# A change to a kernel

A Trainium2 kernel in raw Bass. Each change is traced through the code before it is run; then its result is given, and at the end why.

## The inputs

From the reference program:

~~~python
kernel_name = 'mk_seq_postln_d1_jaxref_r4_3b8f8a'
~~~

The reference program's inputs, by name, type and shape:

~~~text
L0_attn_hidden_states: float32 [8, 512, 512]
L0_attn_in_proj_w: float32 [2048, 512]
L0_attn_conv_w: float32 [1024, 4]
L0_attn_conv_b: float32 [1024]
L0_attn_x_proj_w: float32 [64, 1024]
L0_attn_dt_proj_w: float32 [1024, 32]
L0_attn_dt_proj_b: float32 [1024]
L0_attn_A_log: float32 [1024, 16]
L0_attn_D: float32 [1024]
L0_attn_out_proj_w: float32 [512, 1024]
L0_ffn_gate_w: float32 [8, 512]
L0_ffn_expert_w: float32 [8, 512, 512]
L0_ffn_expert_b: float32 [8, 512]
~~~

## The kernel

This version passes the check below. Parts that the changes do not touch are left out, as marked.

~~~python
from contextlib import ExitStack
import concourse.bass as bass
from concourse import mybir
ALU = mybir.AluOpType
ACT = mybir.ActivationFunctionType
F32 = mybir.dt.float32
U32 = mybir.dt.uint32
I32 = mybir.dt.int32
AX = mybir.AxisListType
P = 128
NB = 8
L = 512
DM = 512
DI = 2 * DM
NS = 16
RANK = DM // 16
TAPS = 4
NE = 8
TOP = 2
KD = DM // P
ND = DI // P
NT = L // P
KX = RANK + 2 * NS
HALF = DI // DM
EPS = 1e-5
# ... lines 26 to 83 stand in the diff
def block_of(piece):
    name = piece[0]
    if name == "z":
        return ("Wz", piece[1]), piece[2] == NT - 1
    if name == "out":
        return ("Wo", piece[1]), piece[2] == NT - 1
# ... lines 90 to 102 stand in the diff
        return k % 2, self.bank_base + k // 2 + 1
    def weights(self, block):
        s, k = self.seg.place[block]
        return s, self.w_base[s] + (k + 1)
# ... lines 107 to 122 stand in the diff
            return ctx.enter_context(nc.sbuf_tensor(name, shape, dt))
        def sem(name):
            return ctx.enter_context(nc.semaphore(name))
# ... lines 126 to 133 stand in the diff
        ones = sb("ones", [P, P])
        ramp = sb("ramp", [P, 2 * NE + NT])
        cw = sb("cw", [P, ND, TAPS])
        cb = sb("cb", [P, ND])
        dtb = sb("dtb", [P, ND])
        dskip = sb("dskip", [P, ND])
# ... lines 140 to 152 stand in the diff
        Ct = [sb(f"Ct{s}", [P, NT, NS]) for s in range(2)]
        y = [sb(f"y{s}", [P, NT, DI]) for s in range(2)]
        zs = [sb(f"zs{s}", [P, DM]) for s in range(2)]
        tokT = sb("tokT", [P, KD, L])
        res = sb("res", [P, NT, DM])
# ... lines 158 to 166 left out
        hits = sb("hits", [P, NT, NE])
        gap = sb("gap", [P, NT])
        eg = sb("eg", [P, NT])
        den = sb("den", [P, NT])
# ... lines 171 to 177 stand in the diff
        begin = sb("begin", [P, NE])
        row = sb("row", [P, NT, NE])
        hit_row = sb("hit_row", [P, NT, TOP, NE])
        place = sb("place", [P, NT, TOP], U32)
# ... lines 182 to 188 stand in the diff
        b_dram = nc.dram_tensor("b_scratch", (NB, NS, L), F32).ap()
        xs_dram = nc.dram_tensor("sorted_tokens", (TILES * P, DM), F32).ap()
        ys_dram = nc.dram_tensor("sorted_results", (TILES * P, DM), F32).ap()
        const_in = sem("const_in")
# ... lines 193 to 204 stand in the diff
        b_loaded = pair("b_loaded")
        sp_step = sem("sp_step")
        sp_ready = sem("sp_ready")
        delta_ready = sem("delta_ready")
        u_ready = sem("u_ready")
        exp_done = sem("exp_done")
        dbu_done = sem("dbu_done")
# ... lines 212 to 217 stand in the diff
        lnv_ready = sem("lnv_ready")
        rstd_ready = sem("rstd_ready")
        x1_ready = sem("x1_ready")
        route_step = sem("route_step")
        gap_ready = sem("gap_ready")
        eg_ready = sem("eg_ready")
        wt_ready = sem("wt_ready")
        hits_ready = sem("hits_ready")
        place_ready = sem("place_ready")
        owner_ready = sem("owner_ready")
# ... lines 228 to 234 stand in the diff
        out_stored = sem("out_stored")
        seen, seen_sp, seen_pool = sem("seen"), sem("seen_sp"), sem("seen_pool")
        def tok(t):
            return slice(t * P, (t + 1) * P)
        def block_src(block):
# ... lines 240 to 245 left out
            elif kind == "Wo":
                src = w_outT[cols, :]
            else:
                src = w_expT[h]
            return src.rearrange("(k p) n -> p k n", p=P)
        NCONST = 12
# ... lines 252 to 262 stand in the diff
                             (dskip[:, :], D.rearrange("(k p) -> p k", p=P)),
                             (negA[:, :, :], A_log.rearrange("(k p) n -> p k n", p=P))):
                with nc.allow_non_contiguous_dma(reason="small constants"):
                    sync.dma_start(dst, src).then_inc(const_in, 16)
            for s in range(2):
# ... lines 268 to 278 stand in the diff
                s = w.weights(("We", k))[0]
                sync.dma_start(wslot[s][:, :, :], block_src(("We", e))).then_inc(w_loaded[s], 16)
            def load_tokens(k):
                s = k % 2
                sync.dma_start(zs[s][:, :], xs_dram[k * P:(k + 1) * P, :]).then_inc(xs_in[s], 16)
# ... lines 284 to 295 stand in the diff
                elif name == "xproj":
                    s, v = w.bank(x)
                    sync.wait_ge(bank_taken[s], v)
                    sync.dma_start(b_dram[w.p], xdbl[RANK:RANK + NS, :]).then_inc(b_stored, 16)
# ... lines 300 to 324 left out
                elif used_up:
                    s, v = w.bank(x)
                    for after in w.seg.after[block]:
                        if after[0] != "We":
                            sync.wait_ge(bank_full[s], v)
                            slot = w.seg.place[block][0]
                            sync.dma_start(wslot[slot][:, :, :], block_src(after)).then_inc(w_loaded[slot], 16)
                        elif after[1] >= 2:
                            sync.wait_ge(bank_full[s], v)
                            load_expert(w, after[1])
# ... lines 335 to 355 stand in the diff
            def accumulate(dst, lhs, rhs, n):
                for k in range(n):
                    mm = nc.tensor.matmul(dst, lhs(k), rhs(k), start=(k == 0), stop=(k == n - 1))
                return mm
            def states(G, n, t, first):
                s = t % 2
                if t == 0:
                    pe.wait_ge(scan_done, G * ND + ND)
                if not (first and n == 0 and t < 2):
                    pe.wait_ge(acc_done, G * NT + (t - 1))
                for j in range(ND):
                    mm = nc.tensor.transpose(hTp[s][:, j * P:(j + 1) * P], hst[n % 2][:, j, tok(t)], ident[:, :])
                mm.then_inc(hT_done, 1)
            def piece(w, x):
# ... lines 370 to 374 left out
                if not (isinstance(v, int) and v == 1):
                    pe.wait_ge(bank_taken[s], v - 1)
                block, used_up = block_of(x)
                if block:
                    slot_w, loads = w.weights(block)
# ... lines 380 to 392 stand in the diff
                    for t in range(NT):
                        mm = nc.tensor.matmul(ps[:, t * NS:(t + 1) * NS], xdbl[0:KX, tok(t)], ident[0:KX, RANK + NS:KX], start=True, stop=True)
                elif name == "yinit":
                    j = x[1]
                    pe.wait_ge(xd_ready, w.p * ND + (j + 1))
                    for t in range(NT):
# ... lines 399 to 410 stand in the diff
                    for k in range(KD):
                        mm = nc.tensor.transpose(ps[:, tok(k)], zs[t % 2][:, tok(k)], ident[:, :])
                elif name == "out":
                    h, t = x[1], x[2]
                    sy, vy = w.bank(("yT", h, t))
                    pe.wait_ge(bank_taken[sy], vy)
# ... lines 417 to 428 left out
                elif name == "wT":
                    pe.wait_ge(wt_ready, w.e + 1)
                    for t in range(NT):
                        mm = nc.tensor.matmul(ps[0:NE, tok(t)], wt[:, t, :], ident[:, :], start=True, stop=True)
                elif name == "bias":
# ... lines 434 to 440 stand in the diff
                        mm = nc.tensor.matmul(ps[:, 0:NE], ones[:, :], hits[:, t, :], start=(t == 0), stop=(t == NT - 1))
                elif name == "rank":
                    for t in range(NT):
                        for i in range(t + 1):
                            mm = nc.tensor.matmul(ps[:, t * NE:(t + 1) * NE], (before if i == t else ones)[:, :], hits[:, i, :],
                                                  start=(i == 0), stop=(i == t))
                elif name == "xsT":
# ... lines 448 to 450 left out
                    for i in range(KD):
                        mm = nc.tensor.transpose(ps[:, tok(i)], zs[slot][:, tok(i)], ident[:, :])
                elif name == "moe":
                    k = x[1]
                    sx, vx = w.bank(("xsT", k))
                    pe.wait_ge(bank_taken[sx], vx)
# ... lines 457 to 527 stand in the diff
                        act.wait_ge(yg_done, w.e * (HALF * NT) + HALF * NT)
                    nc.scalar.activation(y[1 - w.odd][:, :, j * P:(j + 1) * P], ps[:, :].rearrange("p (t d) -> p t d", t=NT),
                                         ACT.Copy).then_inc(bank_taken[s], 1)
                    if j + 2 < ND:
                        skip_term(w, j + 2)
                elif name == "dt":
                    j, a = x[1], side[x[1] % 2]
# ... lines 535 to 552 stand in the diff
                elif name == "ln1":
                    rsqrt(w, 0)
                elif name == "ln2":
                    rsqrt(w, 1)
                elif name == "gate":
# ... lines 558 to 641 stand in the diff
            def norm(w, base, t):
                dve.wait_ge(rstd_ready, w.e * 2 + (base + 1))
                return nc.vector.tensor_scalar(res[:, t, :], res[:, t, :], mv[:, t, 0:1], rstd[:, t:t + 1], ALU.subtract, ALU.mult)
            def stats(w, base, t):
                nc.vector.bn_stats(st[:, t, :], res[:, t, :]).then_inc(st_done, 1)
# ... lines 647 to 651 left out
            def piece(w, x):
                name = x[0]
                if name in ("Ct", "out", "gate", "bias"):
                    s, v = w.bank(x)
                    ps = bank[s]
                    dve.wait_ge(bank_full[s], v)
                if name == "x":
                    j = x[1]
                    s, v = w.bank(x)
                    dve.wait_ge(bank_taken[s], v)
# ... lines 662 to 678 stand in the diff
                        dve.wait_ge(res_in, w.e * 16 + 16)
                    if h:
                        so, vo = w.bank(("out", 0, t))
                        dve.wait_ge(bank_taken[so], vo)
                    nc.vector.tensor_tensor(res[:, t, :], ps[:, :], res[:, t, :], ALU.add).then_inc(bank_taken[s], 1)
# ... lines 684 to 756 left out
                elif name == "combine":
# ... lines 758 to 761 left out
                    for c in range(TOP):
                        if c:
                            dve.wait_ge(combined, w.e * (TOP * NT) + (TOP * t + c + 1))
                        nc.vector.scalar_tensor_tensor(res[:, t, :], choices(t)[c], mix[:, t, c:c + 1], res[:, t, :],
                                                       ALU.mult, ALU.add).then_inc(combined, 1)
                    dve.wait_ge(combined, w.e * (TOP * NT) + (TOP * (t + 1) + 1))
                    stats(w, 1, t)
                elif name == "ln2":
                    aggregate(w, 1)
                elif name == "ln2x":
# ... lines 772 to 781 stand in the diff
                            dve.wait_ge(dbu_done, w.b * (NS * ND) + tile)
# ... lines 783 to 801 stand in the diff
    import concourse.bacc as bacc
    from concourse.bass_utils import run_bass_kernel_spmd
    def arr(name):
# ... lines 805 to 832 left out
~~~

## The check

Each version is built for the chip and then run in the instruction-level simulator with its race detector on. The run must end, and the outputs must be finite and agree with the reference within bounds. A version can fail by a data race, a semaphore race, a deadlock, NaN or inf, wrong values, a read of memory that it has not written, or a refusal by the build. The simulator fills memory that was never written with NaN and refuses most reads of bytes that still belong to an earlier tile.

## Change 1, to the kernel above

~~~diff
--- before.py
+++ after.py
@@ -26,58 +26,59 @@
 TILES = (TOP * L + NE * (P - 1)) // P
 FORI = 3
 USES_BANK = ("z", "yT", "out", "x1T", "gate", "count", "rank", "wT", "bias", "xsT", "moe", "x", "xproj", "Ct", "yinit", "dt")
-def half_pieces(h):
-    z, yt, out = ([(name, h, t) for t in range(NT)] for name in ("z", "yT", "out"))
-    return [z[0], z[1], yt[0], z[2], yt[1], z[3], out[0], yt[2], out[1], yt[3], out[2], out[3]]
-def each(name, n):
-    return [(name, j) for j in range(n)]
-X, YINIT, DT = each("x", ND), each("yinit", ND), each("dt", ND)
-X1T, BIAS, GATHER, COMBINE = each("x1T", NT), each("bias", NT), each("gather", NT), each("combine", NT)
-XST, MOE = each("xsT", TILES), each("moe", TILES)
-EPI_HEAD = [("load_res",)] + half_pieces(0) + half_pieces(1)
-EXPERTS = [XST[0]] + sum([[XST[k + 1], MOE[k]] for k in range(TILES - 1)], []) + [MOE[TILES - 1]]
-SORT = [("count",), ("rank",), ("place",), ("scatter",)]
-END = COMBINE + [("ln2",), ("ln2x",), ("store",)]
-PRO = [("load_hidT",)] + X + [("xsilu",), ("xproj",), ("Ct",)] + YINIT
-EPI = EPI_HEAD + [("ln1",), ("ln1x",)] + X1T + [("gate",)] + SORT + [("load_E",), ("route",), ("wT",)] \
-    + EXPERTS[:6] + BIAS + EXPERTS[6:] + GATHER
-FULL = EPI_HEAD + [("load_hidT",), ("ln1",)] + X[0:2] + [("ln1x",), X[2]] + X1T + [X[3], ("gate",), X[4]] + SORT \
-    + [X[5], ("route",), X[6], ("wT",), X[7], ("load_E",), ("xsilu",)] + BIAS + EXPERTS[:8] + [("xproj",)] + EXPERTS[8:14] \
-    + [("Ct",)] + EXPERTS[14:] + YINIT[:4] + GATHER + YINIT[4:]
-STEPS = NS * NT
-COST = {"z": 34, "x": 34, "out": 34, "moe": 34, "yT": 5, "x1T": 5, "xsT": 5, "yinit": 7, "xproj": 69, "bias": 9, "gather": 5}
-def spread(pieces, with_pro, with_epi):
-    first, last = 2, STEPS - NT
-    total = sum(COST.get(x[0], 3) for x in pieces)
-    steps, done = [[] for _ in range(STEPS)], 0
-    for x in pieces:
-        steps[first + done * (last - first) // total].append(x)
-        done += COST.get(x[0], 3)
-    for q in range(NT):
-        if with_pro:
-            steps[last + q] += DT[2 * q:2 * q + 2]
-        if with_epi:
-            steps[last + q] += END[2 * q:2 * q + 2]
-    return steps
+QUARTERS = ND // 2
+STEPS = NS * QUARTERS
+PRO = [(15, ("load_hx",)), (29, ("load_hz",)), (33, ("xproj",)), (36, ("Ct",))]
+EPI = [(0, ("load_res",)), (20, ("ln1",)), (20, ("ln1x",)), (25, ("gate",)), (27, ("count",)), (27, ("rank",)), (27, ("place",)),
+       (28, ("route",)), (30, ("wT",)), (31, ("load_E",)), (62, ("ln2",)), (63, ("ln2x",)), (63, ("store",))]
+for j in range(ND):
+    at = 17 + 8 * j // 5
+    PRO += [(at + 3, ("sig", j)), (at, ("x", j)), (36 + j, ("yinit", j)), (44 + 8 * j // 5, ("dt", j))]
+for h in range(HALF):
+    for t in range(NT):
+        at = 2 * (h * NT + t)
+        EPI += [(at, ("z", h, t)), (at + 3, ("yT", h, t)), (at + 5, ("out", h, t))]
+for t in range(NT):
+    EPI += [(22 + t // 2, ("x1T", t)), (28 + t // 2, ("scatter", t)), (46 + 3 * t, ("bias", t)), (59 + t // 2, ("gather", t)),
+            (61 + t // 2, ("combine", t))]
+for k in range(TILES):
+    at = 35 + 3 * k // 2
+    EPI += [(at - 2, ("xsT", k)), (at, ("moe", k))]
+ORDER = ("sig", "yT", "xsT", "x1T", "Ct", "yinit", "count", "rank", "place", "z", "x", "out", "moe", "combine", "ln1", "ln2")
+def in_order(pieces):
+    return sorted(pieces, key=lambda x: (x[0], ORDER.index(x[1][0]) if x[1][0] in ORDER else len(ORDER)))
+LAG = {
+    "act": {"sig": 0, "xproj": 2, "gate": 2, "ln2": 1},
+    "dve": {"x": 2, "z": 2, "combine": 0, "ln1": 0, "ln2": 0, "ln2x": 0},
+    "pool": {"gather": 0, "dt": 2},
+}
+DEFAULT_LAG = {"pe": 0, "sp": 0, "act": 1, "dve": 1, "pool": 1}
 class Segment:
-    def __init__(self, steps, blocks, next_blocks):
+    def __init__(self, pieces, blocks, next_blocks, steps=STEPS):
+        self.pieces = in_order(pieces)
         self.steps = steps
-        flat = [x for s in steps for x in s]
-        self.use = {x: k for k, x in enumerate(x for x in flat if x[0] in USES_BANK)}
+        self.use = {x: k for k, x in enumerate(x for _, x in self.pieces if x[0] in USES_BANK)}
         self.blocks = blocks
         self.place = {x: (s, k) for s in range(2) for k, x in enumerate(blocks[s])}
         self.after = {x: (blocks[s] + next_blocks[s:s + 1])[k + 1:k + 2] for x, (s, k) in self.place.items()}
+    def parts(self, engine):
+        if not self.steps:
+            return [[x for _, x in self.pieces]]
+        steps = [[] for _ in range(self.steps)]
+        for at, x in self.pieces:
+            steps[min(self.steps - 1, at + LAG.get(engine, {}).get(x[0], DEFAULT_LAG[engine]))].append(x)
+        return steps
 def slots(*parts):
     return [sum([p[s] for p in parts], []) for s in range(2)]
 W_ZO = [[("Wz", 0), ("Wz", 1)], [("Wo", 0), ("Wo", 1)]]
 W_X = [[("Wx", 0)], [("Wx", 1)]]
 W_E = [[("We", k) for k in range(1, TILES, 2)], [("We", k) for k in range(0, TILES, 2)]]
 FIRST_X, FIRST_ZO = [("Wx", 0), ("Wx", 1)], [("Wz", 0), ("Wo", 0)]
-SEG_FIRST = Segment([PRO + DT], W_X, FIRST_X)
-SEG_PRO = Segment(spread(PRO, True, False), W_X, FIRST_ZO)
-SEG_FULL = Segment(spread(FULL, True, True), slots(W_ZO, W_X, W_E), FIRST_ZO)
-SEG_EPI = Segment(spread(EPI, False, True), slots(W_ZO, W_E), FIRST_ZO)
-SEG_LAST = Segment([EPI + END], slots(W_ZO, W_E), [])
+SEG_FIRST = Segment([x for x in PRO if x[1] != ("load_hz",)], W_X, FIRST_X, 0)
+SEG_PRO = Segment(PRO, W_X, FIRST_ZO)
+SEG_FULL = Segment(PRO + EPI, slots(W_ZO, W_X, W_E), FIRST_ZO)
+SEG_EPI = Segment(EPI + [(15, ("load_hz",))], slots(W_ZO, W_E), FIRST_ZO)
+SEG_LAST = Segment(EPI, slots(W_ZO, W_E), [], 0)
 PRO_USES, EPI_USES = len(SEG_PRO.use) // 2, len(SEG_EPI.use) // 2
 PRO_W, EPI_W = [len(x) for x in SEG_PRO.blocks], [len(x) for x in SEG_EPI.blocks]
 assert len(SEG_FULL.use) == 2 * (PRO_USES + EPI_USES)
@@ -90,13 +91,13 @@
     if name == "moe":
         return ("We", piece[1]), True
     if name == "x":
-        return ("Wx", piece[1] // 4), piece[1] % 4 == 3
+        return ("Wx", piece[1] // KD), piece[1] % KD == KD - 1
     return None, False
-LAST_READER = {block_of(x)[0]: x for x in PRO + EPI if block_of(x)[1]}
+LAST_READER = {block_of(x)[0]: x for _, x in in_order(PRO + EPI) if block_of(x)[1]}
 class When:
-    def __init__(self, seg, b, odd, e_half, p_half, bank_base, w_base):
+    def __init__(self, seg, b, odd, bank_base, w_base):
         self.seg, self.b, self.odd = seg, b, odd
-        self.e, self.p, self.e_half, self.p_half = b - 1, b + 1, e_half, p_half
+        self.e, self.p = b - 1, b + 1
         self.bank_base, self.w_base = bank_base, w_base
     def bank(self, piece):
         k = self.seg.use[piece]
@@ -107,16 +108,16 @@
 def periods(engine, period, last):
     def w_base(pros, epis):
         return [pros * PRO_W[s] + epis * EPI_W[s] for s in range(2)]
-    period(When(SEG_FIRST, -1, 1, 0, 0, 0, w_base(0, 0)))
-    period(When(SEG_PRO, 0, 0, 0, 0, PRO_USES, w_base(1, 0)))
+    period(When(SEG_FIRST, -1, 1, 0, w_base(0, 0)))
+    period(When(SEG_PRO, 0, 0, PRO_USES, w_base(1, 0)))
     per = PRO_USES + EPI_USES
     with engine.Fori(0, FORI) as i:
         for u in range(2):
-            period(When(SEG_FULL, i * 2 + (1 + u), 1 - u, i, i + 1, i * (2 * per) + (2 * PRO_USES + u * per),
+            period(When(SEG_FULL, i * 2 + (1 + u), 1 - u, i * (2 * per) + (2 * PRO_USES + u * per),
                         [i * (2 * (PRO_W[s] + EPI_W[s])) + (2 * PRO_W[s] + u * (PRO_W[s] + EPI_W[s])) for s in range(2)]))
     done = 2 * FORI
-    period(When(SEG_EPI, NB - 1, 1, (NB - 2) // 2, 0, 2 * PRO_USES + done * per, w_base(NB, done)))
-    last(When(SEG_LAST, NB, 0, (NB - 1) // 2, 0, 2 * PRO_USES + done * per + EPI_USES, w_base(NB, done + 1)))
+    period(When(SEG_EPI, NB - 1, 1, 2 * PRO_USES + done * per, w_base(NB, done)))
+    last(When(SEG_LAST, NB, 0, 2 * PRO_USES + done * per + EPI_USES, w_base(NB, done + 1)))
 def build(nc, hid, hidT, w_inT, conv_w, conv_b, w_xT, w_dtT, dt_b, A_log, D, w_outT, gateT, w_expT, exp_b, ident_c, before_c, ramp_c, out):
     with ExitStack() as ctx:
         def sb(name, shape, dt=F32):
@@ -126,8 +127,8 @@
         def pair(name):
             return [sem(f"{name}{s}") for s in range(2)]
         w_x = sb("w_x", [P, ND, KX])
-        w_dt = sb("w_dt", [RANK, DI])
-        expb = sb("expb", [NE, DM])
+        w_rows = sb("w_rows", [KX + NE, DI])
+        w_dt, expb = w_rows[0:RANK, :], w_rows[KX:KX + NE, 0:DM]
         gate = sb("gate", [P, KD, NE])
         ident = sb("ident", [P, P])
         before = sb("before", [P, P])
@@ -140,13 +141,13 @@
         negA = sb("negA", [P, ND, NS])
         eps = sb("eps", [P, 1])
         wslot = [sb(f"wslot{s}", [P, KD, DM]) for s in range(2)]
-        hT = [sb(f"hidT{s}", [P, KD, L]) for s in range(2)]
+        hT = sb("hidT", [P, KD, L])
         xpre = [sb(f"xpre{s}", [P, L + TAPS - 1]) for s in range(2)]
-        xact = sb("xact", [P, ND, L])
-        xdbl = sb("xdbl", [KX, L])
+        rows = sb("rows", [KX + NE, L])
+        xdbl, wTs = rows[0:KX, :], rows[KX:KX + NE, :]
         side = [sb(f"side{s}", [P, L]) for s in range(2)]
-        delta = sb("delta", [P, ND, L])
-        u = sb("u", [P, ND, L])
+        delta = [sb(f"delta{s}", [P, ND, L]) for s in range(2)]
+        u = [sb(f"u{s}", [P, ND, L]) for s in range(2)]
         Bbc = [sb(f"Bbc{s}", [P, L]) for s in range(2)]
         dbu = [sb(f"dbu{s}", [P, L]) for s in range(4)]
         hst = [sb(f"hst{s}", [P, ND, L]) for s in range(2)]
@@ -171,7 +172,6 @@
         mix = sb("mix", [P, NT, TOP])
         hit_w = sb("hit_w", [P, NT, TOP, NE])
         wt = sb("wt", [P, NT, NE])
-        wTs = sb("wTs", [NE, L])
         over = sb("over", [P, NE, NT])
         tiles = sb("tiles", [P, NE])
         end = sb("end", [P, NE])
@@ -182,7 +182,7 @@
         past = sb("past", [1, TILES, NE])
         owner = sb("owner", [1, TILES])
         tile_expert = sb("tile_expert", [1, TILES], I32)
-        ysb = [sb(f"ysb{s}", [P, DM]) for s in range(2)]
+        ysb = sb("ysb", [P, DM])
         dA = [ctx.enter_context(nc.psum_tensor(f"dA{s}", [P, L], F32)) for s in range(2)]
         hTp = [ctx.enter_context(nc.psum_tensor(f"hTp{s}", [P, DI], F32)) for s in range(2)]
         bank = [ctx.enter_context(nc.psum_tensor(f"bank{s}", [P, 512], F32)) for s in range(2)]
@@ -193,12 +193,13 @@
         negA_ready = sem("negA_ready")
         pads_ready = sem("pads_ready")
         w_loaded = pair("w_loaded")
-        hidT_in = pair("hidT_in")
+        hidT_in = sem("hidT_in")
         res_in = sem("res_in")
         bank_full = pair("bank_full")
         bank_taken = pair("bank_taken")
         tap_done = sem("tap_done")
         conv_done = sem("conv_done")
+        sig_step = sem("sig_step")
         x_ready = sem("x_ready")
         xd_ready = sem("xd_ready")
         b_stored = sem("b_stored")
@@ -212,6 +213,8 @@
         scan_done = sem("scan_done")
         hT_done = sem("hT_done")
         acc_done = sem("acc_done")
+        zsig_step = sem("zsig_step")
+        zy_done = sem("zy_done")
         yg_done = sem("yg_done")
         st_done = sem("st_done")
         mv_ready = sem("mv_ready")
@@ -228,7 +231,7 @@
         xs_zeroed = sem("xs_zeroed")
         scattered = sem("scattered")
         xs_in = pair("xs_in")
-        ys_stored = pair("ys_stored")
+        ys_stored = sem("ys_stored")
         gathered = sem("gathered")
         combined = sem("combined")
         out_ready = sem("out_ready")
@@ -252,11 +255,11 @@
         def tile_slot(k):
             return k % 2, k // 2 + 1, (TILES + 1 - k % 2) // 2
         def choices(t):
-            return tokT[:, t, :], (zs + ysb)[t][:, :]
+            return tokT[:, t, :], (zs[0][:, :], zs[1][:, :], ysb[:, :], xpre[0][:, TAPS - 1:])[t]
         blk = ctx.enter_context(nc.Block())
         @blk.sync
         def _(sync):
-            for dst, src in ((w_x[:, :, :], w_xT.rearrange("(k p) n -> p k n", p=P)), (w_dt[:, :], w_dtT), (expb[:, :], exp_b),
+            for dst, src in ((w_x[:, :, :], w_xT.rearrange("(k p) n -> p k n", p=P)), (w_dt, w_dtT), (expb, exp_b),
                              (gate[:, :, :], gateT.rearrange("(k p) n -> p k n", p=P)), (ident[:, :], ident_c), (before[:, :], before_c), (ramp[:, :], ramp_c),
                              (cw[:, :, :], conv_w.rearrange("(k p) n -> p k n", p=P)),
                              (cb[:, :], conv_b.rearrange("(k p) -> p k", p=P)), (dtb[:, :], dt_b.rearrange("(k p) -> p k", p=P)),
@@ -268,11 +271,9 @@
                 sync.dma_start(wslot[s][:, :, :], block_src(FIRST_X[s])).then_inc(w_loaded[s], 16)
             sync.sem_inc(out_stored, 1)
             sync.wait_ge(pads_ready, 5)
-            sync.dma_start(xs_dram.rearrange("(k p) c -> p k c", p=P), ysb[0][:, :].unsqueeze(1).broadcast_to((P, TILES, DM))).then_inc(xs_zeroed, 16)
-            def load_B(w, n):
-                if n == 0:
-                    sync.wait_ge(b_stored, w.b * 16 + 16)
-                sync.dma_start(Bbc[n % 2][:, :], b_dram[w.b, n:n + 1, :].broadcast_to((P, L))).then_inc(b_loaded[n % 2], 16)
+            sync.dma_start(xs_dram.rearrange("(k p) c -> p k c", p=P), ysb[:, :].unsqueeze(1).broadcast_to((P, TILES, DM))).then_inc(xs_zeroed, 16)
+            def load_B(b, n):
+                sync.dma_start(Bbc[n % 2][:, :], b_dram[b, n:n + 1, :].broadcast_to((P, L))).then_inc(b_loaded[n % 2], 16)
             def load_expert(w, k):
                 sync.sem_inc(seen_sp, 1)
                 e = sync.value_load(tile_expert[0:1, k:k + 1], min_val=0, max_val=NE - 1)
@@ -284,12 +285,17 @@
             def piece(w, x):
                 name = x[0]
                 block, used_up = block_of(x)
-                if name == "load_hidT":
-                    slot = 1 - w.odd
+                if name == "load_hx":
                     if w.seg is SEG_FULL:
-                        s, v = w.bank(("z", 1, NT - 1))
+                        s, v = w.bank(("z", HALF - 1, NT - 1))
                         sync.wait_ge(bank_full[s], v)
-                    sync.dma_start(hT[slot][:, :, :], hidT[w.p].rearrange("(k p) t -> p k t", p=P)).then_inc(hidT_in[slot], 16)
+                    elif w.seg is SEG_PRO:
+                        sync.wait_ge(x_ready, w.p * ND)
+                    sync.dma_start(hT[:, :, :], hidT[w.p].rearrange("(k p) t -> p k t", p=P)).then_inc(hidT_in, 16)
+                elif name == "load_hz":
+                    s, v = w.bank(("z", HALF - 1, NT - 1) if w.seg is SEG_EPI else ("x", ND - 1))
+                    sync.wait_ge(bank_full[s], v)
+                    sync.dma_start(hT[:, :, :], hidT[w.b].rearrange("(k p) t -> p k t", p=P)).then_inc(hidT_in, 16)
                 elif name == "load_res":
                     sync.wait_ge(out_stored, w.e * (16 * NT) + 1)
                     sync.dma_start(res[:, :, :], hid[w.e].rearrange("(t p) c -> p t c", p=P)).then_inc(res_in, 16)
@@ -335,21 +341,23 @@
                     if name == "moe":
                         k = x[1]
                         sync.wait_ge(bank_taken[s], v)
-                        sync.dma_start(ys_dram[k * P:(k + 1) * P, :], ysb[k % 2][:, :]).then_inc(ys_stored[k % 2], 16)
+                        sync.dma_start(ys_dram[k * P:(k + 1) * P, :], ysb[:, :]).then_inc(ys_stored, 16)
             def period(w):
-                if w.seg is not SEG_FIRST:
-                    for n in range(2):
-                        if w.seg is not SEG_PRO:
-                            sync.wait_ge(dbu_done, w.b * (NS * ND) + (n - 1) * ND)
-                        load_B(w, n)
-                for step, pieces in enumerate(w.seg.steps):
-                    n, q = step // NT, step % NT
-                    if w.seg is not SEG_FIRST and q == 0 and 1 <= n < NS - 1:
-                        sync.wait_ge(dbu_done, w.b * (NS * ND) + n * ND)
-                        load_B(w, n + 1)
+                for step, pieces in enumerate(w.seg.parts("sp")):
+                    n, q = step // QUARTERS, step % QUARTERS
+                    if w.seg.steps and q == 0:
+                        if not (w.seg is SEG_PRO and n == 0):
+                            sync.wait_ge(dbu_done, w.b * (NS * ND) + n * ND)
+                        if n + 1 < NS:
+                            load_B(w.b, n + 1)
+                        elif w.seg is not SEG_EPI:
+                            load_B(w.p, 0)
                     for x in pieces:
                         piece(w, x)
-            periods(sync, period, lambda w: [piece(w, x) for x in EPI + END])
+                if w.seg is SEG_FIRST:
+                    sync.wait_ge(b_stored, 16)
+                    load_B(w.p, 0)
+            periods(sync, period, period)
             sync.wait_ge(out_stored, 16 * NT * NB + 1)
         @blk.tensor
         def _(pe):
@@ -380,13 +388,13 @@
                     W = wslot[slot_w]
                     pe.wait_ge(w_loaded[slot_w], loads * 16)
                 if name == "x":
-                    j, slot = x[1], 1 - w.odd
+                    j = x[1]
                     if j == 0:
-                        pe.wait_ge(hidT_in[slot], w.p_half * 16 + 16)
-                    mm = accumulate(ps[:, :], lambda k: W[:, k, tok(j % 4)], lambda k: hT[slot][:, k, :], KD)
+                        pe.wait_ge(hidT_in, 16 if w.seg is SEG_FIRST else w.p * 32)
+                    mm = accumulate(ps[:, :], lambda k: W[:, k, tok(j % KD)], lambda k: hT[:, k, :], KD)
                 elif name == "xproj":
                     pe.wait_ge(x_ready, w.p * ND + ND)
-                    mm = accumulate(ps[0:KX, :], lambda k: w_x[:, k, :], lambda k: xact[:, k, :], ND)
+                    mm = accumulate(ps[0:KX, :], lambda k: w_x[:, k, :], lambda k: u[1 - w.odd][:, k, :], ND)
                 elif name == "Ct":
                     sx, vx = w.bank(("xproj",))
                     pe.wait_ge(bank_taken[sx], vx)
@@ -399,12 +407,12 @@
                         mm = nc.tensor.transpose(ps[:, tok(t)], side[j % 2][:, tok(t)], ident[:, :])
                 elif name == "dt":
                     j = x[1]
-                    mm = nc.tensor.matmul(ps[:, :], w_dt[0:RANK, j * P:(j + 1) * P], xdbl[0:RANK, :], start=True, stop=True)
+                    mm = nc.tensor.matmul(ps[:, :], w_dt[:, j * P:(j + 1) * P], xdbl[0:RANK, :], start=True, stop=True)
                 elif name == "z":
-                    slot, t = 1 - w.odd, x[2]
+                    t = x[2]
                     if x[1] == 0 and t == 0:
-                        pe.wait_ge(hidT_in[slot], w.e_half * 16 + 16)
-                    mm = accumulate(ps[:, :], lambda k: hT[slot][:, k, tok(t)], lambda k: W[:, k, :], KD)
+                        pe.wait_ge(hidT_in, 2 * NB * 16 if w.seg is SEG_LAST else w.e * 32 + 48)
+                    mm = accumulate(ps[:, :], lambda k: hT[:, k, tok(t)], lambda k: W[:, k, :], KD)
                 elif name == "yT":
                     h, t = x[1], x[2]
                     pe.wait_ge(yg_done, w.e * (HALF * NT) + (h * NT + t + 1))
@@ -434,7 +442,7 @@
                     t = x[1]
                     sy, vy = w.bank(("wT",))
                     pe.wait_ge(bank_taken[sy], vy)
-                    mm = nc.tensor.matmul(ps[:, :], wTs[0:NE, tok(t)], expb[0:NE, :], start=True, stop=True)
+                    mm = nc.tensor.matmul(ps[:, :], wTs[:, tok(t)], expb, start=True, stop=True)
                 elif name == "count":
                     pe.wait_ge(hits_ready, w.e + 1)
                     for t in range(NT):
@@ -457,71 +465,63 @@
                     mm = accumulate(ps[:, :], lambda i: tokT[:, i, tok(k % NT)], lambda i: W[:, i, :], KD)
                 mm.then_inc(bank_full[s], 1)
             def period(w):
-                first = isinstance(w.b, int) and w.b == 0
-                for step, pieces in enumerate(w.seg.steps):
-                    n, q = step // NT, step % NT
-                    if w.seg is not SEG_FIRST:
-                        if n == 0:
-                            if not first and q < 2:
-                                for t in (2 * q, 2 * q + 1):
-                                    states(w.b * NS - 1, NS - 1, t, False)
-                        else:
-                            states(w.b * NS + (n - 1), n - 1, q, first)
+                first = w.seg is SEG_PRO
+                for step, pieces in enumerate(w.seg.parts("pe")):
+                    n, q = step // QUARTERS, step % QUARTERS
+                    if w.seg.steps and not (first and n == 0):
+                        for t in ((), (0, 1), (2,), (3,))[q]:
+                            states(w.b * NS + (n - 1), (n - 1) % NS, t, first)
                     for x in pieces:
                         piece(w, x)
             def last(w):
                 for t in range(NT):
                     states(NB * NS - 1, NS - 1, t, False)
-                for x in EPI + END:
-                    piece(w, x)
+                period(w)
             pe.wait_ge(const_in, 16 * NCONST)
             pe.wait_ge(pads_ready, 5)
             periods(pe, period, last)
         @blk.scalar
         def _(act):
+            nc.scalar.preload_act_table_set("natural_log_exp_and_others")
             act.wait_ge(const_in, 16 * NCONST)
             nc.scalar.activation(negA[:, :, :], negA[:, :, :], ACT.Exp).then_inc(negA_ready, 1)
             act.wait_ge(negA_ready, 2)
             act.wait_ge(pads_ready, 3)
             def skip_term(w, j):
                 act.wait_ge(x_ready, w.p * ND + (j + 1))
-                nc.scalar.activation(side[j % 2][:, :], xact[:, j, :], ACT.Copy, scale=dskip[:, j:j + 1]).then_inc(xd_ready, 1)
+                nc.scalar.activation(side[j % 2][:, :], u[1 - w.odd][:, j, :], ACT.Copy, scale=dskip[:, j:j + 1]).then_inc(xd_ready, 1)
             def rsqrt(w, base):
                 act.wait_ge(mv_ready, w.e * (2 * NT) + (base + 1) * NT)
                 nc.scalar.activation(lnv[:, :], mv[:, :, 1], ACT.Ln, bias=eps[:, 0:1]).then_inc(lnv_ready, 1)
                 act.wait_ge(lnv_ready, w.e * 2 + (base + 1))
                 nc.scalar.activation(rstd[:, :], lnv[:, :], ACT.Exp, scale=-0.5).then_inc(rstd_ready, 1)
-            def table(name):
-                nc.scalar.preload_act_table_set(name)
             def piece(w, x):
                 name = x[0]
-                if name in ("z", "xsilu"):
-                    table("silu_and_others")
-                elif name in ("ln1", "ln2") or x == ("dt", 0):
-                    table("natural_log_exp_and_others")
                 if name in ("x", "xproj", "yinit", "dt", "z", "yT", "x1T", "wT", "xsT", "moe"):
                     s, v = w.bank(x)
                     ps = bank[s]
                     act.wait_ge(bank_full[s], v)
                 if name == "x":
                     j = x[1]
-                    if not (isinstance(w.p, int) and w.p == 0 and j < 2):
-                        act.wait_ge(conv_done, w.p * ND + (j - 1))
-                    if not (isinstance(w.p, int) and w.p == 0):
-                        act.wait_ge(u_ready, w.p * ND)
-                    nc.scalar.activation(xact[:, j, :], ps[:, :], ACT.Identity, bias=cb[:, j:j + 1], scale=cw[:, j, TAPS - 1:TAPS])
+                    if not (w.seg is SEG_FIRST and j < 2):
+                        act.wait_ge(x_ready, w.p * ND + (j - 1))
+                    nc.scalar.activation(u[1 - w.odd][:, j, :], ps[:, :], ACT.Identity, bias=cb[:, j:j + 1], scale=cw[:, j, TAPS - 1:TAPS])
                     nc.scalar.activation(xpre[j % 2][:, TAPS - 1:], ps[:, :], ACT.Copy).then_inc(bank_taken[s], 1)
-                elif name == "xsilu":
-                    for j in range(ND):
-                        act.wait_ge(conv_done, w.p * ND + (j + 1))
-                        nc.scalar.activation(xact[:, j, :], xact[:, j, :], ACT.Silu).then_inc(x_ready, 1)
-                    table("exp_and_others")
-                    for j in range(2):
-                        skip_term(w, j)
+                elif name == "sig":
+                    j, base = x[1], w.p * (3 * ND) + 3 * x[1]
+                    a = xpre[j % 2][:, TAPS - 1:]
+                    act.wait_ge(conv_done, w.p * ND + (j + 1))
+                    nc.scalar.activation(a, u[1 - w.odd][:, j, :], ACT.Exp, scale=-1.0).then_inc(sig_step, 1)
+                    act.wait_ge(sig_step, base + 1)
+                    nc.scalar.activation(a, a, ACT.Ln, bias=1.0).then_inc(sig_step, 1)
+                    act.wait_ge(sig_step, base + 2)
+                    nc.scalar.activation(a, a, ACT.Exp, scale=-1.0).then_inc(sig_step, 1)
                 elif name == "xproj":
                     if not (isinstance(w.p, int) and w.p == 0):
                         act.wait_ge(b_stored, w.p * 16)
-                    nc.scalar.activation(xdbl[:, :], ps[0:KX, :], ACT.Copy).then_inc(bank_taken[s], 1)
+                    nc.scalar.activation(xdbl, ps[0:KX, :], ACT.Copy).then_inc(bank_taken[s], 1)
+                    for j in range(2):
+                        skip_term(w, j)
                 elif name == "yinit":
                     j = x[1]
                     if w.seg is SEG_FULL:
@@ -535,18 +535,24 @@
                     if not (isinstance(w.p, int) and w.p == 0 and j < 2):
                         act.wait_ge(delta_ready, w.p * ND + (j - 1))
                     nc.scalar.activation(a[:, :], ps[:, :], ACT.Abs, bias=dtb[:, j:j + 1]).then_inc(sp_step, 1)
-                    if w.seg is not SEG_FIRST:
-                        act.wait_ge(exp_done, w.b * (NS * ND) + ((NS - 1) * ND + j + 1))
-                    nc.scalar.activation(delta[:, j, :], ps[:, :], ACT.Relu, bias=dtb[:, j:j + 1]).then_inc(bank_taken[s], 1)
+                    nc.scalar.activation(delta[1 - w.odd][:, j, :], ps[:, :], ACT.Relu, bias=dtb[:, j:j + 1]).then_inc(bank_taken[s], 1)
                     act.wait_ge(sp_step, w.p * (2 * ND) + (2 * j + 1))
                     nc.scalar.activation(a[:, :], a[:, :], ACT.Exp, scale=-1.0).then_inc(sp_step, 1)
                     act.wait_ge(sp_step, w.p * (2 * ND) + (2 * j + 2))
                     nc.scalar.activation(a[:, :], a[:, :], ACT.Ln, bias=1.0).then_inc(sp_ready, 1)
                 elif name == "z":
-                    if x[1:] == (0, 0):
+                    i = x[1] * NT + x[2]
+                    if i == 0:
                         act.wait_ge(combined, w.e * (TOP * NT) + 1)
-                    nc.scalar.activation(zs[x[2] % 2][:, :], ps[:, :], ACT.Silu).then_inc(bank_taken[s], 1)
-                    table("exp_and_others")
+                    else:
+                        act.wait_ge(yg_done, w.e * (HALF * NT) + i)
+                    base = w.e * (2 * HALF * NT) + 2 * i
+                    nc.scalar.activation(zs[i % 2][:, :], ps[:, :], ACT.Copy)
+                    nc.scalar.activation(ysb[:, :], ps[:, :], ACT.Exp, scale=-1.0).then_inc(bank_taken[s], 1)
+                    act.wait_ge(bank_taken[s], v)
+                    nc.scalar.activation(ysb[:, :], ysb[:, :], ACT.Ln, bias=1.0).then_inc(zsig_step, 1)
+                    act.wait_ge(zsig_step, base + 1)
+                    nc.scalar.activation(ysb[:, :], ysb[:, :], ACT.Exp, scale=-1.0).then_inc(zsig_step, 1)
                 elif name in ("yT", "x1T", "xsT"):
                     t = x[-1] % NT
                     nc.scalar.activation(tokT[:, :, tok(t)], ps[:, :].rearrange("p (k t) -> p k t", k=KD), ACT.Copy).then_inc(bank_taken[s], 1)
@@ -558,84 +564,86 @@
                     act.wait_ge(gap_ready, w.e + 1)
                     nc.scalar.activation(eg[:, :], gap[:, :], ACT.Exp).then_inc(eg_ready, 1)
                 elif name == "moe":
-                    slot, come, tiles_in = tile_slot(x[1])
-                    if come > 1:
-                        act.wait_ge(ys_stored[slot], w.e * (16 * tiles_in) + 16 * (come - 1))
-                    nc.scalar.activation(ysb[slot][:, :], ps[:, :], ACT.Copy).then_inc(bank_taken[s], 1)
+                    k = x[1]
+                    if k:
+                        act.wait_ge(ys_stored, w.e * (16 * TILES) + 16 * k)
+                    nc.scalar.activation(ysb[:, :], ps[:, :], ACT.Copy).then_inc(bank_taken[s], 1)
                 elif name == "wT":
-                    nc.scalar.activation(wTs[:, :], ps[0:NE, :], ACT.Copy).then_inc(bank_taken[s], 1)
+                    nc.scalar.activation(wTs, ps[0:NE, :], ACT.Copy).then_inc(bank_taken[s], 1)
             def period(w):
-                for step, pieces in enumerate(w.seg.steps):
-                    n, q = step // NT, step % NT
-                    if w.seg is not SEG_FIRST:
+                for step, pieces in enumerate(w.seg.parts("act")):
+                    n, q = step // QUARTERS, step % QUARTERS
+                    if w.seg.steps:
                         for j in (2 * q, 2 * q + 1):
                             if n == 0:
                                 act.wait_ge(u_ready, w.b * ND + (j + 1))
-                            if not (isinstance(w.b, int) and w.b == 0 and n == 0 and j < 2):
+                            if not (w.seg is SEG_PRO and n == 0 and j < 2):
                                 act.wait_ge(scan_done, w.b * (NS * ND) + (n * ND + j - 1))
-                            nc.scalar.activation(dA[j % 2][:, :], delta[:, j, :], ACT.Exp, scale=negA[:, j, n:n + 1]).then_inc(exp_done, 1)
+                            nc.scalar.activation(dA[j % 2][:, :], delta[w.odd][:, j, :], ACT.Exp, scale=negA[:, j, n:n + 1]).then_inc(exp_done, 1)
                     for x in pieces:
                         piece(w, x)
-            periods(act, period, lambda w: [piece(w, x) for x in EPI + END])
+            periods(act, period, period)
         @blk.gpsimd
         def _(pool):
             def piece(w, x):
                 if x[0] == "scatter":
-                    pool.wait_ge(place_ready, w.e + 1)
-                    pool.sem_inc(seen_pool, 1)
-                    for t in range(NT):
-                        for c in range(TOP):
-                            nc.gpsimd.indirect_dma_start(xs_dram[:, :], bass.IndirectOffsetOnAxis(ap=place[:, t, c:c + 1], axis=0),
-                                                         res[:, t, :], None).then_inc(scattered, 16)
+                    t = x[1]
+                    if t == 0:
+                        pool.wait_ge(place_ready, w.e + 1)
+                        pool.sem_inc(seen_pool, 1)
+                    for c in range(TOP):
+                        nc.gpsimd.indirect_dma_start(xs_dram[:, :], bass.IndirectOffsetOnAxis(ap=place[:, t, c:c + 1], axis=0),
+                                                     res[:, t, :], None).then_inc(scattered, 16)
                 elif x[0] == "gather":
                     t = x[1]
                     if t == 0:
-                        for k in range(2):
-                            slot, _, tiles_in = tile_slot(k)
-                            pool.wait_ge(ys_stored[slot], w.e * (16 * tiles_in) + 16 * tiles_in)
-                            pool.sem_inc(seen_pool, 1)
+                        pool.wait_ge(ys_stored, w.e * (16 * TILES) + 16 * TILES)
+                        pool.sem_inc(seen_pool, 1)
                     for c in range(TOP):
                         nc.gpsimd.indirect_dma_start(choices(t)[c], None, ys_dram[:, :],
                                                      bass.IndirectOffsetOnAxis(ap=place[:, t, c:c + 1], axis=0)).then_inc(gathered, 16)
+                elif x[0] == "sig":
+                    j, x_j = x[1], u[1 - w.odd][:, x[1], :]
+                    pool.wait_ge(sig_step, w.p * (3 * ND) + 3 * (j + 1))
+                    nc.gpsimd.tensor_tensor(x_j, x_j, xpre[j % 2][:, TAPS - 1:], ALU.mult).then_inc(x_ready, 1)
                 elif x[0] == "dt":
                     delta_of(w, x[1])
             def delta_of(w, j):
+                d, x_j = delta[1 - w.odd][:, j, :], u[1 - w.odd][:, j, :]
                 pool.wait_ge(sp_ready, w.p * ND + (j + 1))
-                nc.gpsimd.tensor_tensor(delta[:, j, :], delta[:, j, :], side[j % 2][:, :], ALU.add).then_inc(delta_ready, 1)
+                nc.gpsimd.tensor_tensor(d, d, side[j % 2][:, :], ALU.add).then_inc(delta_ready, 1)
                 pool.wait_ge(delta_ready, w.p * ND + (j + 1))
-                if w.seg is not SEG_FIRST:
-                    pool.wait_ge(dbu_done, w.b * (NS * ND) + ((NS - 1) * ND + j + 1))
-                nc.gpsimd.tensor_tensor(u[:, j, :], delta[:, j, :], xact[:, j, :], ALU.mult).then_inc(u_ready, 1)
+                nc.gpsimd.tensor_tensor(x_j, d, x_j, ALU.mult).then_inc(u_ready, 1)
             def period(w):
-                for step, pieces in enumerate(w.seg.steps):
-                    n, q = step // NT, step % NT
-                    if w.seg is not SEG_FIRST:
+                for step, pieces in enumerate(w.seg.parts("pool")):
+                    n, q = step // QUARTERS, step % QUARTERS
+                    if w.seg.steps:
                         if q == 0:
                             pool.wait_ge(b_loaded[n % 2], w.b * (16 * NS // 2) + 16 * (n // 2 + 1))
                         for j in (2 * q, 2 * q + 1):
                             if n == 0:
                                 pool.wait_ge(u_ready, w.b * ND + (j + 1))
-                            if not (isinstance(w.b, int) and w.b == 0 and n == 0 and j < 4):
+                            if not (w.seg is SEG_PRO and n == 0 and j < 4):
                                 pool.wait_ge(scan_done, w.b * (NS * ND) + (n * ND + j - 3))
-                            nc.gpsimd.tensor_tensor(dbu[j % 4][:, :], u[:, j, :], Bbc[n % 2][:, :], ALU.mult).then_inc(dbu_done, 1)
+                            nc.gpsimd.tensor_tensor(dbu[j % 4][:, :], u[w.odd][:, j, :], Bbc[n % 2][:, :], ALU.mult).then_inc(dbu_done, 1)
                     for x in pieces:
                         piece(w, x)
             pool.wait_ge(xs_zeroed, 16)
-            periods(pool, period, lambda w: [piece(w, x) for x in EPI + END])
+            periods(pool, period, period)
         @blk.vector
         def _(dve):
             for s in range(2):
                 nc.vector.memset(xpre[s][:, 0:TAPS - 1], 0.0).then_inc(pads_ready, 1)
             dve.sem_inc(combined, 1)
             nc.vector.memset(eps[:, :], EPS).then_inc(pads_ready, 1)
-            nc.vector.memset(ysb[0][:, :], 0.0).then_inc(pads_ready, 1)
+            nc.vector.memset(ysb[:, :], 0.0).then_inc(pads_ready, 1)
             nc.vector.memset(ones[:, :], 1.0).then_inc(pads_ready, 1)
             dve.wait_ge(negA_ready, 1)
             nc.vector.tensor_scalar(negA[:, :, :], negA[:, :, :], -1.0, None, ALU.mult).then_inc(negA_ready, 1)
-            def states(step, t, n, odd, first):
-                dve.wait_ge(hT_done, step * NT + (t + 1))
+            def states(G, n, t, odd, first):
+                dve.wait_ge(hT_done, G * NT + (t + 1))
                 if not (first and n == 0):
-                    dve.wait_ge(acc_done, step * NT + (t + 1 - NT))
+                    dve.wait_ge(acc_done, G * NT + (t + 1 - NT))
                 nc.vector.scalar_tensor_tensor(y[odd][:, t, :], hTp[t % 2][:, :], Ct[odd][:, t, n:n + 1], y[odd][:, t, :],
                                                ALU.mult, ALU.add).then_inc(acc_done, 1)
             ROUTE_STEPS = 2 * NT + 12
@@ -662,17 +670,22 @@
                     for k in range(TAPS - 1):
                         if k:
                             dve.wait_ge(tap_done, w.p * (2 * ND) + (2 * j + k))
-                        tap = nc.vector.scalar_tensor_tensor(xact[:, j, :], xpre[j % 2][:, k:k + L], cw[:, j, k:k + 1], xact[:, j, :], ALU.mult, ALU.add)
+                        x_j = u[1 - w.odd][:, j, :]
+                        tap = nc.vector.scalar_tensor_tensor(x_j, xpre[j % 2][:, k:k + L], cw[:, j, k:k + 1], x_j, ALU.mult, ALU.add)
                         tap.then_inc(conv_done if k == TAPS - 2 else tap_done, 1)
                 elif name == "Ct":
                     nc.vector.tensor_copy(Ct[1 - w.odd][:, :, :], ps[:, 0:NT * NS].rearrange("p (t n) -> p t n", t=NT)).then_inc(bank_taken[s], 1)
                 elif name == "z":
                     h, t = x[1], x[2]
+                    i = w.e * (HALF * NT) + (h * NT + t)
                     s, v = w.bank(x)
                     dve.wait_ge(bank_taken[s], v)
                     if h == 0:
                         dve.wait_ge(acc_done, w.e * (NS * NT) + (NS - 1) * NT + t + 1)
-                    nc.vector.tensor_tensor(zs[t % 2][:, :], zs[t % 2][:, :], y[1 - w.odd][:, t, h * DM:(h + 1) * DM], ALU.mult).then_inc(yg_done, 1)
+                    nc.vector.tensor_tensor(zs[t % 2][:, :], zs[t % 2][:, :], y[1 - w.odd][:, t, h * DM:(h + 1) * DM], ALU.mult).then_inc(zy_done, 1)
+                    dve.wait_ge(zy_done, i + 1)
+                    dve.wait_ge(zsig_step, i * 2 + 2)
+                    nc.vector.tensor_tensor(zs[t % 2][:, :], zs[t % 2][:, :], ysb[:, :], ALU.mult).then_inc(yg_done, 1)
                 elif name == "out":
                     h, t = x[1], x[2]
                     if h == 0 and t == 0:
@@ -772,10 +785,10 @@
                     for t in range(NT):
                         norm(w, 1, t).then_inc(out_ready, 1)
             def period(w):
-                first = isinstance(w.b, int) and w.b == 0
-                for step, pieces in enumerate(w.seg.steps):
-                    n, q = step // NT, step % NT
-                    if w.seg is not SEG_FIRST:
+                first = w.seg is SEG_PRO
+                for step, pieces in enumerate(w.seg.parts("dve")):
+                    n, q = step // QUARTERS, step % QUARTERS
+                    if w.seg.steps:
                         for j in (2 * q, 2 * q + 1):
                             tile = n * ND + j + 1
                             dve.wait_ge(exp_done, w.b * (NS * ND) + tile)
@@ -783,19 +796,17 @@
                             if not (first and n < 2):
                                 dve.wait_ge(hT_done, w.b * (NS * NT) + (n - 1) * NT)
                             nc.vector.tensor_tensor_scan(hst[n % 2][:, j, :], dA[j % 2][:, :], dbu[j % 4][:, :], 0.0, ALU.mult, ALU.add).then_inc(scan_done, 1)
-                        if n == 0:
-                            if not first and q < 2:
-                                for t in (2 * q, 2 * q + 1):
-                                    states(w.b * NS - 1, t, NS - 1, 1 - w.odd, False)
-                        else:
-                            states(w.b * NS + (n - 1), q, n - 1, w.odd, first)
                     for x in pieces:
                         piece(w, x)
+                    if w.seg.steps:
+                        m, t = (n - 1, q - 1) if q else (n - 2, NT - 1)
+                        if not (first and m < 0):
+                            states(w.b * NS + m, m % NS, t, w.odd if m >= 0 else 1 - w.odd, first and m == 0)
             def last(w):
+                states(NB * NS - 2, NS - 2, NT - 1, 1, False)
                 for t in range(NT):
-                    states(NB * NS - 1, t, NS - 1, 1, False)
-                for x in EPI + END:
-                    piece(w, x)
+                    states(NB * NS - 1, NS - 1, t, 1, False)
+                period(w)
             periods(dve, period, last)
 def kernel(**inputs):
     import numpy as np
~~~

### Trace

1. Hunks in diff order.
 - Schedule: `half_pieces`/`spread` give way to timed `PRO`/`EPI` lists, `LAG` per engine, `Segment.parts`; `STEPS` becomes 16*4 = 64.
 - `When` loses `e_half`, `p_half`.
 - Buffers: `w_dt`/`expb` become row views of `w_rows` [56, 1024]; `xdbl`/`wTs` become views of `rows` [56, 512]; one `hT`, one `ysb`; `delta` and `u` doubled; `xact` gone.
 - Semaphores: single `hidT_in`, `ys_stored`; new `sig_step`, `zsig_step`, `zy_done`.
 - `choices(t)` now uses `zs0`, `zs1`, `ysb`, `xpre[0][:, 3:]`.
 - SP: `load_hx`, `load_hz`, `load_B(b, n)`. PE: states placed at q = 1, 2, 3.
 - ACT: silu built from Exp, Ln, Exp. Pool: `sig` multiply. DVE: two multiplies for z, states after the pieces.

2. Operand partitions. KX = 32+32 = 64, not 56, so `rows` is [72, L] and `wTs` is partitions 64..71; `expb` is `w_rows[64:72, 0:512]`. Matmul `bias` takes both at partition 64, which is a row-tile start, K = 8. ACT writes `wTs` from PSUM 0..7 to SBUF 64..71, a start at a quadrant boundary. `w_dt[:, j*P:(j+1)*P]` and `xdbl[0:RANK, :]` start at 0. The matmul operands are legal by the tile position rule in the Trainium skill's TensorE page.

3. Space. `delta`, `u` two each: 4*16 KiB = 64 KiB, where `xact`, `delta`, `u` took 48; `hT` falls from 16 to 8 KiB, `ysb` by 2, `wTs` by 2, `expb` by 2. Net change is 16-8-2-2-2 = +2 KiB. The full total includes left-out lines, but the growth is small.

4. Bank order. `use` follows `in_order(PRO+EPI)`, sorted by (time, ORDER). PE has lag 0 and `parts` preserves order, so PE issue matches use order. ACT and DVE empty the banks with different lags. PE waits `bank_taken[s] >= v-1` before refilling. Does any consumer order clash? z at 0 is taken by ACT at lag 1, step 1. DVE takes `out` at lag 1. An increment of `bank_taken[s]` for use v happens only after `bank_full[s] >= v`, and PE fills v only after v-1 is taken, so counts stay ordered whatever the engine.

5. Deadlock between in-order engines. z i at at=2i: PE 2i, ACT 2i+1, DVE 2i+2; yT at 2i+3 PE, ACT 2i+4; out at 2i+5 PE, DVE 2i+6. ACT for z i waits `yg_done >= e*8+i`, meaning z i-1 on DVE, listed at step 2i. ACT step 2i+1 comes later, so it closes. At z 0 ACT waits `combined >= e*8+1`, the previous segment's store of combine, already past.
 DVE z t with h = 0 waits `acc_done >= e*64+60+t+1`. For period b = e+1, states of n-1 = -1: step 0 runs `m = -2`, t = 3; step 1 runs m = -1, t = 0; step 2 t = 1; step 3 t = 2; step 4 t = 3. DVE z t is at step 2t+2, after states t at steps 1+t. z 0 at step 2: states 0 at step 1. z 3 at step 8. Fine.

6. PE states. Step q = 1 issues t = 0, 1; q = 2 t = 2; q = 3 t = 3. t = 0 waits `scan_done >= G*8+8`, G = b*16+n-1, complete at DVE's last step of n-1. For t < 2 it waits `acc_done >= G*4 + t-1`: t = 0 needs G*4-1, i.e. the prior G's t = 2, on DVE step n,q=3 of the previous group; t = 1 needs G*4, the prior t = 3, which DVE runs at the end of step q = 0 of this n. PE at q = 1 comes later. t = 2 needs t = 0, at the end of DVE's q = 1; t = 3 needs t = 1 at q = 2.
 DVE scans at n wait `hT_done >= b*64+(n-1)*4`, i.e. all transposes of n-2, issued by PE at (n-1, q=3). Scan step (n,0) overwrites `hst[n%2]`, last read by n-2. This closes.
 The DVE scan waits before reading PSUM by `exp_done`; ACT's exp of tile j at (n, q) waits for the scan of tile j-2, and at n = 0 also for `u_ready`.

7. `last`: DVE first runs G = 126, t = 3, odd 1; then 127, t = 0..3. The SEG_EPI period ended with (15, q=3): m = 14, t = 2, which is G = 7*16+14 = 126. Consistent. PE had all G = 126 transposes issued in that period.

8. Is y overwritten early? `yinit` writes `y[1-w.odd]` on ACT at 37+j, guarded by `yg_done >= e*8+8`. The z multiplies read `y[1-w.odd]` of e until DVE step 16. Closed.

9. `hT` counting. Loads: FIRST hx (16), PRO hx (32), PRO hz (48), then per FULL hx, hz. PE x in PRO: p = 1 waits `w.p*32` = 32. FULL b=1, p=2 waits 64: loads so far 3+1 = 4, 64. z there: e = 0, waits 48. z in EPI: b = 7, e = 6: 240; loads: 3+12 = 15, 240. LAST: 2*8*16 = 256, one more hz in EPI. Data: hz in period b loads `hidT[w.b]`, next period's e = b. Correct. Overwrite guards: hx after z(1,3) `bank_full`; hz after x 7 full. SP hx at 15, PE z(1,3) at 14, x 0 at 17. In PRO hx waits `x_ready >= 8`, all of FIRST. In EPI hz waits z(1,3), SP step 15. Two hidT loads in flight are separated by PE's matmuls, which waited for the former; PRO hx follows x matmuls of FIRST that waited 16. Closed.

10. x chain. x j at 17+8j//5: 17,18,20,21,23,24,26,28. ACT x lag 1, DVE x lag 2, ACT sig at at+3, lag 0; pool sig at+4. ACT x j waits `x_ready >= p*8+j-1`, i.e. pool sig j-2. For j = 2: ACT step 21; pool sig 0 step 21. Pool sig 0 waits ACT sig 0 at step 20. Pool at step 21 first does its dbu work: j of that quarter waits `scan_done` at j-3, which in turn needs DVE, which needs exps of earlier quarters. At step 21, q=1, pool tiles 2,3 need scan_done up to tile 0 (n*8+0), made by DVE step 20 scans, needing ACT step 20 exps and pool step 20. No use of ACT step 21's x. ACT step 21 exps need scan n*8+2 at most, i.e. tiles up to 1 plus tile 2 by DVE step 21. DVE step 21 scan tile 2 needs dbu tile 2 (pool step 21 start) and earlier DVE pieces: DVE x at 19+. DVE x 1 (18+2 = 20) waits ACT x 1 step 19. Fine.
 ACT sig j at at+3: sig 2 at 23; conv_done for 2 from DVE x 2 step 22. j = 3: ACT x 24? at = 21, ACT 22; needs pool sig 1 at 18+4 = 22. ACT sig 1 at 21. Pool 22 before ACT 22's x: ACT step 22 pieces run after exps; pool needs only sig_step. j = 4: ACT 24, pool sig 2 at 20+4 = 24, sig ACT 23. j = 7: ACT 29, pool sig 5 at 28. Fine.

11. In-place `u`. ACT x writes `u[1-odd]`, read two periods back by dbu as `u[odd]` of b-1. Those dbu reads end with period b-1; does ACT order after them? The write at step 18 follows ACT exps whose `scan_done` waits imply DVE scans that waited `dbu_done`. Closed. `delta[1-odd]` likewise follows its exps on ACT. Skip terms read `u` before dt overwrites: ACT `yinit` j at 37+j, skip_term j+2; pool dt at 44+8j//5+2 with `sp_ready` after ACT's dt j. skip_term 7 is at ACT step 42, before ACT dt 0 at 45, and queue-ordered with `sp_ready`; completion on strict FIFO ACT is stated by the Trainium skill for queues. xproj's PE read: Ct and xdbl follow it.

12. FIRST order: steps 0, one list sorted by time. Sequence x0 17, x1 18, sig0 20, x2 20, sig1 21, x3, sig2 23, x4 23... ORDER puts sig before x. x 2 on ACT needs `x_ready` 1: sig 0 precedes at time 20. x 3 (21): sig 1 at 21 precedes. x 5 (24): sig 3 at 24. x 6 (26): sig 4 at 26, needs before it. x 7 (28): sig 5 at 27. DVE and PE fine: PE x 3 needs bank x 1 taken.

13. `xpre[0][:, 3:]` as gather target for t = 3. Gather is pool step 60; sig and conv finished by step 32. The left-out gather t guard: DVE combine at 62, then next period's x write by ACT at 18, after `combined`? ACT z 0 waits only `combined >= e*8+1`. Its later ACT write follows `combined >= e*8+1`, which with the initial `sem_inc(combined, 1)` means all eight combines of the previous batch. `ysb` and `zs` close by the same wait. For the moe copies, `ys_stored >= 16k` serializes the single buffer, TILES = 15.

14. z scratch. The Exp write of `ysb` at i waits `yg_done` i, so the DVE read of i-1 has ended. `zsig_step` counts 2 per z: ACT waits base+1, DVE waits 2i+2. `zs[i%2]` is reused after ACT took yT of i-2 at step 2i, before step 2i+1. Closed.

15. B path, the removed wait. Old `load_B` had `if n == 0: sync.wait_ge(b_stored, w.b * 16 + 16)`. New `load_B(b, n)` has no wait. After SEG_FIRST, `sync.wait_ge(b_stored, 16)` covers batch 0. For batch 1, SEG_PRO (b = 0, p = 1): at step 33 SP issues `dma_start(b_dram[1], xdbl[32:48])` incrementing `b_stored` to 32. At step 60 (n = 15, q = 0) SP waits `dbu_done >= 120` and issues `load_B(1, 0)`, reading `b_dram[1, 0]`.

16. Does `dbu_done >= 120` imply `b_stored >= 32`? Pool's dbu chain waits `b_loaded`, `u_ready` for b = 0 and `scan_done`. ACT's printed wait is `b_stored, w.p * 16` = 16 at this xproj, the previous store. The wait for 32 comes only at the next period's xproj. Pool's and DVE's printed lines have none. SP lines 300 to 324 are left out and their pieces cannot be read; no printed wait on `b_stored` supplies it. Bbc's own reuse is ordered, but no printed wait on `b_stored` orders the DRAM read after the DRAM write.

17. Does the shared SP queue order them? The Trainium skill's DMA page says two DMAs through the same engine are not ordered, and the reader must wait on the first's completion semaphore. The 27-step gap makes stale data unlikely in simulated time. The same pair recurs for every FULL period.

18. Weighing: counts, banks, deadlock order and spaces close. The DRAM store and load of `b_scratch` with no printed wait on `b_stored` between them is present on every schedule, first in SEG_PRO, and the race detector would be expected to report it before any value differs. The residual doubt is an ordering wait among the left-out lines. The forecast is a data race.

Verdict before the run: it fails with a data race (chance of passing: 27 in 100).

### Result

The version passed the check.

## Why change 1 passed

A near version deadlocked:

~~~text
DeadlockException: Deadlock detected!
simulate(): machine quiescent with 23 timeline(s) still parked — deadlock:
  core 0 I-11629: parked on SemWait { wait: SyncWait { sync_type: semaphore, id: 113, ant_name: Some("sig_step"), wait_mode: sem_ge_reg, wait_value: None, wait_reg: Some("Pool_tmp_11626") }, receive_overhead_ns: 35 }
  core 0 I-14566: parked on SemWait { wait: SyncWait { sync_type: semaphore, id: 131, ant_name: Some("st_done"), wait_mode: sem_ge_reg, wait_value: None, wait_reg: Some("DVE_tmp_14200") }, receive_overhead_ns: 11 }
[cut]
~~~

From that version to this one:

~~~diff
--- before.py
+++ after.py
@@ -30,5 +30,5 @@
 STEPS = NS * QUARTERS
 PRO = [(15, ("load_hx",)), (29, ("load_hz",)), (33, ("xproj",)), (36, ("Ct",))]
-EPI = [(0, ("load_res",)), (19, ("ln1",)), (20, ("ln1x",)), (25, ("gate",)), (27, ("count",)), (27, ("rank",)), (27, ("place",)),
+EPI = [(0, ("load_res",)), (20, ("ln1",)), (20, ("ln1x",)), (25, ("gate",)), (27, ("count",)), (27, ("rank",)), (27, ("place",)),
        (28, ("route",)), (30, ("wT",)), (31, ("load_E",)), (62, ("ln2",)), (63, ("ln2x",)), (63, ("store",))]
 for j in range(ND):
@@ -45,10 +45,10 @@
     at = 35 + 3 * k // 2
     EPI += [(at - 2, ("xsT", k)), (at, ("moe", k))]
-RANK_OF = {name: r for r, name in enumerate(("sig", "yT", "xsT", "x1T", "Ct", "yinit", "count", "rank"))}
+ORDER = ("sig", "yT", "xsT", "x1T", "Ct", "yinit", "count", "rank", "place", "z", "x", "out", "moe", "combine", "ln1", "ln2")
 def in_order(pieces):
-    return sorted(pieces, key=lambda x: (x[0], RANK_OF.get(x[1][0], len(RANK_OF))))
+    return sorted(pieces, key=lambda x: (x[0], ORDER.index(x[1][0]) if x[1][0] in ORDER else len(ORDER)))
 LAG = {
-    "act": {"sig": 0, "xproj": 2, "ln1": 2, "gate": 2, "ln2": 1},
-    "dve": {"x": 2, "z": 2, "combine": 0, "ln2": 0, "ln2x": 0},
+    "act": {"sig": 0, "xproj": 2, "gate": 2, "ln2": 1},
+    "dve": {"x": 2, "z": 2, "combine": 0, "ln1": 0, "ln2": 0, "ln2x": 0},
     "pool": {"gather": 0, "dt": 2},
 }
~~~

The riskiest place is the order of pieces inside one engine's in-order list. The rule comes from the code: a wait must not precede, on its own queue, the piece that feeds it.

`out` (1, 3) has `at = 14`, so it sits at 19 and on DVE at step 20. `ln1` is now at 20 with DVE lag 0, also step 20. `parts` walks `self.pieces` in time order, so the 19 entry is appended first, and the statistics exist before `ln1` waits for them. `combine` 2 and 3 and `ln2` all sit at 62 with DVE lag 0; there `ORDER` puts `"combine"` before `"ln2"`.

In the near version `ln1` was at 19 with DVE lag 1, step 20 too. `RANK_OF` gave `out` and `ln1` the same rank. The sort is stable and `EPI` lists `ln1` first, so DVE met `ln1` before `out` (1, 3). That fits DVE parked on `st_done`; Pool parked on `sig_step` is likely downstream. The message does not name the pair, and the lines with the wait of `ln1` and the statistics of `out` are not printed. `ln2` before `combine` 2 and 3 at 62 had the same fault, but `ln1` comes earlier. ACT's `ln1` is at step 21 in both versions. The lists before the change kept this order by hand: `EPI_HEAD` before `("ln1",)`, `COMBINE` before `("ln2",)`.

The trace in hindsight. Step 16 found no printed wait on `b_stored` between the store of `b_dram[w.p]` and `load_B(w.p, 0)`. Step 18 turned that into a race "present on every schedule". The run reported none. What orders the pair, or whether the detector looks at it, is not shown. The skill page has a dependent DMA wait on the first's semaphore, and the pass settles nothing about it on a chip (not run).

Step 5 followed z, yT and `out` but never `("ln1",)`, and no step visited `ln2`. Step 18's "deadlock order" closed without them. Listing DVE step 20 from `LAG`, and the ties at 62 from `ORDER`, would have shown both safe.

Step 10 misread counts. ACT's exps at step 21 need `scan_done` n*8+2, tiles 0 and 1, not tile 2. Pool's tile 3 needs n*8, which is tile 7 of the previous n, not tile 0. It also put x 5 at 24: 17 + 40//5 is 25, so ACT's sig 5 is at step 28 and Pool's at 29, and step 12's "x 5 (24)" and "sig 5 at 27" should be 25 and 28. The order still holds, since ACT's x 7 is at step 29 and in SEG_FIRST `ORDER` puts sig 5 before x 7 at 28. Step 11's "two periods back" is one: `u[1 - w.odd]` of period b is `u[w.odd]` of period b-1. Step 1's row count of 56 was wrong, as step 2 noted: it is 72.

To carry over. When hand-ordered lists become timed pieces with per-engine lags, write out each engine's list for every step where a consumer and its last producer meet, and for each tie check the sort key and the stable input order.
